# A change to a kernel

A Trainium2 kernel in raw Bass. Each change is traced through the code before it is run; then its result is given, and at the end why.

## The inputs

The reference program's inputs, by name, type and shape:

~~~text
x: float32 [8, 1024, 128]
adj: int32 [1024, 1024]
L0_gnn_Wq: float32 [128, 128]
L0_gnn_bq: float32 [128]
L0_gnn_Wk: float32 [128, 128]
L0_gnn_bk: float32 [128]
L0_gnn_Wv: float32 [128, 128]
L0_gnn_bv: float32 [128]
L0_gnn_Wo: float32 [128, 128]
L0_gnn_bo: float32 [128]
L0_gnn_gamma: float32 [128]
L0_gnn_beta: float32 [128]
L0_ffn_Wg: float32 [128, 8]
L0_ffn_bg: float32 [8]
L0_ffn_bias: float32 [8]
L0_ffn_W1: float32 [8, 128, 256]
L0_ffn_b1: float32 [8, 256]
L0_ffn_W2: float32 [8, 256, 128]
L0_ffn_b2: float32 [8, 128]
~~~

## The kernel

This version passes the check below. Parts that the changes do not touch are left out, as marked.

~~~python
from contextlib import ExitStack
import numpy as np
import concourse.bass as bass
from concourse import mybir
F32 = mybir.dt.float32
F32R = mybir.dt.float32r
BF16 = mybir.dt.bfloat16
I32 = mybir.dt.int32
ALU = mybir.AluOpType
ACT = mybir.ActivationFunctionType
AX = mybir.AxisListType
P = 128
B, N, D = 8, 1024, 128
H = 4
DH = D // H
TB = N // P
TILES = B * TB
QC = 512
NQ = N // QC
G = NQ * TB
E, HID = 8, 256
HC = HID // P
CH = B * N // QC
TC = QC // P
EPS = 1e-5
LOW = float(np.exp(np.float32(-10.0)))
HIGH = float(np.exp(np.float32(10.0)))
# ... lines 28 to 30 left out
STACK_DMAS = 2 * H * 4
FW_DMAS = 8
STQ_DMAS = H * 4
BEFORE_EXP = 14
TOP_STEPS = 22
# ... lines 36 to 41 left out
def build(nc, t):
    ctx = ExitStack()
    with ctx:
        def sb(name, shape, dt=F32, where=ctx):
            return where.enter_context(nc.sbuf_tensor(name, shape, dt))
        def sem(name):
# ... lines 48 to 56 stand in the diff
        wg = sb("wg", [P, E])
# ... lines 58 to 63 stand in the diff
        xn = sb("xn", [P, TB, D], F32, att)
        xT = sb("xT", [P, N], F32, att)
        stack += [[sb(f"stack_{n}1", [P, H, N], F32R, att) for n in "qk"]]
        bound = sb("bound", [P, TB, N], F32, att)
        probs = [sb(f"probs{i}", [P, H, QC], F32, att) for i in range(2)]
        xnb = [sb(f"xnb{i}", [P, TB, D], F32, att) for i in range(2)]
        v = [sb(f"v{i}", [P, TB, D], F32, att) for i in range(2)]
        lnden = sb("lnden", [P, QC], F32, att)
        rden = [sb(f"rden{i}", [P, QC], F32, att) for i in range(2)]
# ... lines 73 to 75 left out
        wT = [sb(f"wT_{n}", [P, D], F32, att) for n in "qkvo"]
        wraw = xT[:, 0:4 * D].rearrange("p (n d) -> p n d", n=4)
        bo_all = sb("bo_all", [P, D], F32, att)
        bo_row = lnden[:, 0:D]
# ... lines 80 to 87 left out
        adj_in = bound[:, :, :].bitcast(I32)
        adj01 = [p[:, :, :].bitcast(BF16) for p in probs]
        att.close()
        w1 = [sb(f"w1_{part}", [P, E, HC, P], F32R) for part in ("hi", "lo")]
# ... lines 92 to 120 stand in the diff
        sc = [ctx.enter_context(nc.psum_tensor(f"scores{i}", [P, 2, QC], F32)) for i in range(2)]
        pctx = [ctx.enter_context(nc.psum_tensor(f"pctx{i}", [P, QC], F32)) for i in range(2)]
        pden = ctx.enter_context(nc.psum_tensor("pden", [P, QC], F32))
        misc = ctx.enter_context(nc.psum_tensor("misc", [P, QC], F32))
        mask_banks = [sc[i][:, k, :].bitcast(BF16) for i in range(2) for k in range(2)]
        s_x0, s_x, s_adj, s_w, s_fw = (sem(f"s_{n}_loaded") for n in ("x0", "x", "adj", "w", "fw"))
        s_stk = [sem(f"s_stack{i}") for i in range(2)]
        s_stq = [sem(f"s_stack_q_end{i}") for i in range(2)]
        s_id0, s_id = sem("s_id0"), sem("s_ident")
        s_wT, s_wTe = sem("s_wT"), sem("s_wT_copied")
        s_bo, s_boe = sem("s_bo"), sem("s_bo_ready")
        s_a01, s_mT, s_mk = sem("s_adj01"), sem("s_maskT"), sem("s_bound")
# ... lines 133 to 137 left out
        s_S, s_e, s_p, s_U = sem("s_scores"), sem("s_exp"), sem("s_probs"), sem("s_pctx")
        s_den, s_ln, s_R, s_pc, s_add = (sem(f"s_{n}") for n in ("pden", "lnden", "rden", "part_ctx", "ctxs"))
        s_O, s_res = sem("s_oproj"), sem("s_res")
        s_st2, s_r2, s_ln2, s_x1 = sem("s_stats2"), sem("s_rstd2"), sem("s_ln2"), sem("s_x1")
        s_c1, s_c2 = sem("s_aggr1"), sem("s_aggr2")
        s_pick, s_r8 = sem("s_pick"), sem("s_rank8")
        s_wp = sem("s_weight_parts")
        s_c3, s_st3, s_r3, s_x2 = sem("s_aggr3"), sem("s_stats3"), sem("s_rstd3"), sem("s_x2")
        s_x2T, s_x2s, s_x2h, s_x2l = (sem(f"s_{n}") for n in ("x2T", "x2T_copied", "x2_upper", "x2_parts"))
        s_g, s_top, s_d2 = sem("s_gates"), sem("s_top2_steps"), sem("s_exp_difference")
        s_cTT, s_cT, s_cb = sem("s_combT"), sem("s_combT_copied"), sem("s_weight_spread")
# ... lines 149 to 158 left out
        def batches(eng, batch):
            in_pairs(eng, B, batch)
        def chunks(eng, chunk):
            in_pairs(eng, CH, chunk)
        first = lambda b: isinstance(b, int) and b == 0
        last = lambda b: isinstance(b, int) and b == B - 1
# ... lines 165 to 170 left out
        def _(sp):
# ... lines 172 to 175 left out
            for n, w in enumerate("qkv"):
                sp.dma_start(small[:, n:n + 1], t[f"L0_gnn_b{w}"].rearrange("(p a) -> p a", a=1)).then_inc(s_w, 16)
            for dst, name in ((gamma, "L0_gnn_gamma"), (beta, "L0_gnn_beta"), (bo_row, "L0_gnn_bo")):
                sp.dma_start(dst[:, :], t[name].partition_broadcast(P)).then_inc(s_w, 16)
            sp.dma_start(adj_in, t["adj"].rearrange("(j p) k -> p j k", p=P)).then_inc(s_adj, 16)
            sp.dma_start(xall[:, TB:, :], xv[:, TB:, :]).then_inc(s_x, 16)
            def stacks(p, half, par):
                if not (isinstance(p, int) and p < 2):
                    sp.wait_ge(s_S, (p - 1) * (2 * G))
                for n, cols, pieces, done in ((0, slice(0, QC), 1, s_stk), (1, slice(0, N), 3, s_stk),
                                              (0, slice(QC, N), 4, s_stq)):
                    for lower, written in enumerate((s_upper, s_lo)):
                        sp.wait_ge(written, p * 4 + pieces)
                        for g in ((lower, lower + 2) if n else (2 * lower, 2 * lower + 1)):
                            for h in range(H):
                                sp.dma_start(stack[par][n][DH * g:DH * (g + 1), h, cols].bitcast(F32),
                                             parts[n][lower][DH * h:DH * (h + 1), cols].bitcast(F32))\
                                    .then_inc(done[par], 16)
            def batch(b, half, par):
# ... lines 195 to 215 stand in the diff
            with sp.Fori(0, CH) as c:
                sp.wait_ge(s_oa, c + 1)
                sp.dma_start(ov[:, bass.ts(c, TC), :], xall[:, bass.ts(c, TC), :]).then_inc(s_o, 16)
            sp.wait_ge(s_o, CH * 16)
        @block.gpsimd
        def _(pool):
            pool.memset(ones[:, :], 1.0).then_inc(s_id0, 1)
            pool.memset(ident[:, :], 0.0).then_inc(s_id0, 1)
            pool.memset(identb[:, :], 0.0).then_inc(s_id0, 1)
            pool.memset(neghalf[:, :], -0.5).then_inc(s_id0, 1)
            pool.wait_ge(s_id0, 4)
            for m in (ident, identb):
                pool.affine_select(out=m[:, :], in_=m[:, :], compare_op=ALU.not_equal, fill=1.0, base=0,
                                   pattern=[[-1, P]], channel_multiplier=1).then_inc(s_id, 1)
            def rstd1_of(p):
                pool.wait_ge(s_st1, p + 1)
                pool.tensor_tensor(rstd1[:, :], mv1[:, :, 1], neghalf[:, 0:TB], ALU.pow).then_inc(s_r1, 1)
# ... lines 233 to 251 left out
            def norm2(b, qc, step):
                k = b * NQ + qc
                if step == 0:
                    pool.wait_ge(s_st2, k + 1)
                    pool.tensor_tensor(rstd2[:, :], mv2[:, qc, :, 1], neghalf[:, 0:TC], ALU.pow).then_inc(s_r2, 1)
                    pool.wait_ge(s_r2, k * 2 + 1)
                    pool.tensor_tensor(shift2[:, :], mv2[:, qc, :, 0], rstd2[:, :], ALU.mult).then_inc(s_r2, 1)
                elif step == 1:
                    wait_apart(pool, s_r2, k * 2 + 2)
                    for n in range(TC):
                        q = pool.tensor_scalar(res[qc][:, n, :], res[qc][:, n, :], rstd2[:, n:n + 1],
                                               shift2[:, n:n + 1], ALU.mult, ALU.add)
                    q.then_inc(s_ln2, 1)
                elif step == 2:
                    wait_apart(pool, s_ln2, k * 2 + 1)
                    pool.tensor_tensor(res[qc][:, :, :], res[qc][:, :, :],
                                       gamma[:, :].unsqueeze(1).to_broadcast([P, TC, D]), ALU.mult).then_inc(s_ln2, 1)
                else:
                    wait_apart(pool, s_ln2, k * 2 + 2)
                    xq = xall[:, bass.ds(b * TB + qc * TC, TC), :]
                    pool.tensor_tensor(xq, xq, res[qc][:, :, :], ALU.add).then_inc(s_x1, 1)
            def add_context(b, g):
                if g % TB == 0:
                    return
                pool.wait_ge(s_pc, b * G + g + 1)
                if not (first(b) and g == 1):
                    pool.wait_ge(s_add, b * ADDS + adds_to(g) - 1)
                pool.tensor_tensor(ctxs[g // TB][:, :], ctxs[g // TB][:, :], part_ctx[(adds_to(g) - 1) % 2][:, :],
                                   ALU.add).then_inc(s_add, 1)
            def into_parts(raw, parts, n):
                upper, lower = parts
                pool.tensor_scalar(upper, raw, 1.0, 0.0, ALU.mult, ALU.add).then_inc(s_wp, 1)
                pool.wait_ge(s_wp, 2 * n + 1)
                pool.tensor_tensor(lower, raw, upper.bitcast(F32), ALU.subtract).then_inc(s_wp, 1)
# ... lines 286 to 294 stand in the diff
                        rstd1_of(b + 1)
                    if g in (8, 9, 10, 11) and not last(b):
                        split(b + 1, g - 8)
                    if g >= 2:
                        add_context(b, g - 2)
                    elif not first(b):
                        add_context(b - 1, G - 2 + g)
                    if not first(b) and g in (0, 1, 3, 4):
                        norm2(b - 1, 0, (0, 1, 3, 4).index(g))
                    if not last(b):
                        if g == 6:
                            x_beta(b + 1)
                        if g == 7:
# ... lines 308 to 315 stand in the diff
            x_beta(0)
            for n in range(4):
                split(0, n)
# ... lines 319 to 346 stand in the diff
                    if not (isinstance(p, int) and p < 2):
                        wait_apart(pool, s_up, p * E - E)
                    pool.tensor_scalar(x2p[j][0][:, :], x2s[:, :], 1.0, 0.0, ALU.mult, ALU.add).then_inc(s_x2h, 1)
                else:
                    wait_apart(pool, s_x2h, p + 1)
                    pool.tensor_tensor(x2p[j][1][:, :], x2s[:, :], x2p[j][0][:, :].bitcast(F32), ALU.subtract)\
                        .then_inc(s_x2l, 1)
            def lower_hidden(c, e):
# ... lines 355 to 357 left out
                pool.tensor_tensor(hid[e % 2][1][:, 0, :], act_m[e % 2][:, 0, :], hid[e % 2][0][:, 0, :].bitcast(F32),
                                   ALU.subtract).then_inc(s_hl[0], 1)
            def chunk(c, half, par):
                for e in range(E):
                    if e >= 1:
                        lower_hidden(c, e - 1)
                    elif not first(c):
                        lower_hidden(c - 1, E - 1)
                    if not at_end(c):
                        if e == 0:
# ... lines 368 to 376 stand in the diff
        def _(pe):
            pe.wait_ge(s_w, 160)
            pe.wait_ge(s_id, 2)
            for n in range(4):
                q = pe.transpose(misc[:, P * n:P * (n + 1)], wraw[:, n, :], ident[:, :])
            q.then_inc(s_wT, 1)
            pe.wait_ge(s_wTe, 2)
            pe.matmul(misc[:, 0:D], rden[0][:, 0:P], wT[3][:, :], start=True, stop=True).then_inc(s_bo, 1)
            def mask():
                pe.wait_ge(s_a01, 1)
                for k in range(TB):
                    if k >= 4:
                        pe.wait_ge(s_mk, k - 3)
# ... lines 390 to 392 left out
                    q.then_inc(s_mT, 1)
                pe.wait_ge(s_mk, TB)
# ... lines 395 to 426 left out
            def oproj(b, qc, ahead):
                pe.wait_ge(s_add, b * ADDS + adds_to(TB * qc + TB - 1))
                if qc == 0:
                    if ahead:
                        pe.wait_ge(s_Ve, b * 2 + 4)
                    else:
# ... lines 433 to 438 stand in the diff
                q.then_inc(s_O, 1)
            def scores(b, half, par, g, u):
                qc, kt = g // TB, g % TB
                if g == 0 and u == 0:
                    pe.wait_ge(s_stk[par], half * (16 * STACK_DMAS) + 16 * STACK_DMAS)
                if g == TB and u == 0:
                    pe.wait_ge(s_stq[par], half * (16 * STQ_DMAS) + 16 * STQ_DMAS)
                if not (first(b) and g == 0):
                    pe.wait_ge(s_p, b * (2 * G) + 2 * g + u - 1)
# ... lines 448 to 451 left out
                q.then_inc(s_S, 1)
            def context(b, par, g):
# ... lines 454 to 456 left out
                if not (first(b) and g < 2):
                    pe.wait_ge(s_pc, b * G + g - 1)
# ... lines 459 to 461 left out
                q.then_inc(s_U, 1)
            def sums(b, g):
                pe.wait_ge(s_p, b * (2 * G) + 2 * g + 2)
                if not (first(b) and g == 0):
                    pe.wait_ge(s_ln, b * G + g)
                for h in range(H):
# ... lines 468 to 473 stand in the diff
                    if g >= 2:
                        context(b, par, g - 2)
                    elif not first(b):
                        context(b - 1, 1 - par, G - 2 + g)
                    scores(b, half, par, g, 1)
                    if g >= 1:
                        sums(b, g - 1)
                    elif not first(b):
                        sums(b - 1, G - 1)
                    if not last(b):
                        if g in (5, 6):
                            transposes(b + 1, g - 5)
                        if g in (7, 8, 9, 10):
                            qk(b + 1, g - 7)
                        if g in (11, 12):
                            vproj(b + 1, g - 11)
                    if g == 3 and not first(b):
# ... lines 491 to 496 stand in the diff
                qk(0, n)
            for c in range(2):
                vproj(0, c)
            mask()
            batches(pe, batch)
# ... lines 502 to 523 stand in the diff
                    pe.wait_ge(s_oa, p - 1)
                for n in range(TC):
                    q = pe.transpose(misc[0:2 * E, P * n:P * (n + 1)], comb2[:, n, :], ident[:, :])
                q.then_inc(s_cTT, 1)
            def turn_y(c, p):
                pe.wait_ge(s_ye, c + 1)
                if p is not None:
                    pe.wait_ge(s_top, p * TOP_STEPS + 1)
                else:
                    pe.wait_ge(s_cT, CH)
# ... lines 534 to 536 left out
            def up(c, par, e):
                if e == 0:
                    pe.wait_ge(s_x2l, c + 1)
# ... lines 540 to 568 left out
            def chunk(c, half, par):
                for e in range(E):
# ... lines 571 to 573 left out
                    if e >= 2:
                        down(c, par, e - 2)
                    elif not first(c):
# ... lines 577 to 582 stand in the diff
                        if e == 3:
                            gates(c + 1)
                    if e == 4 and not first(c):
# ... lines 586 to 594 stand in the diff
            chunks(pe, chunk)
            down(CH - 1, 1, E - 2)
            down(CH - 1, 1, E - 1)
# ... lines 598 to 600 left out
        def _(act):
# ... lines 602 to 614 left out
            def hi(p, half, par, n):
                act.wait_ge(s_QK, p * 4 + n + 1)
                if n == 0 and not first(p):
                    for done, dmas in ((s_stk, STACK_DMAS), (s_stq, STQ_DMAS)):
                        act.wait_ge(done[1 - par], half * (16 * dmas) + (16 * dmas if par else 0))
                which, c = QK_PIECES[n]
                act.activation(parts[which][1][:, QC * c:QC * (c + 1)].bitcast(F32), misc[:, :],
                               ACT.Identity, bias=small[:, which:which + 1]).then_inc(s_hi, 1)
            def vcopy(p, par, c):
                act.wait_ge(s_V, p * 2 + c + 1)
                act.activation(v[par][:, 4 * c:4 * c + 4, :], misc[:, :].rearrange("p (n d) -> p n d", n=4),
                               ACT.Copy).then_inc(s_Ve, 1)
            def exp(b, g):
                for u in range(2):
                    act.wait_ge(s_S, b * (2 * G) + 2 * g + u + 1)
                    act.activation(sc[u][:, :, :], sc[u][:, :, :], ACT.Exp, scale=SCALE).then_inc(s_e, 1)
            def one_over_sums(b, g):
                act.wait_ge(s_den, b * G + g + 1)
                if not (first(b) and g == 0):
                    act.wait_ge(s_R, b * G + g)
                act.activation(lnden[:, :], pden[:, :], ACT.Ln).then_inc(s_ln, 1)
                act.wait_ge(s_ln, b * G + g + 1)
# ... lines 637 to 642 stand in the diff
                        p, phalf, ppar = b + 1, half + (1 if par else 0), 1 - par
                        if g in (6, 7):
                            copies(p, g - 6)
                        if g in (8, 9, 10, 11):
# ... lines 647 to 652 stand in the diff
                            norm(b + 1, k)
                    if g >= 1:
                        one_over_sums(b, g - 1)
                    elif not first(b):
                        one_over_sums(b - 1, G - 1)
# ... lines 658 to 660 left out
            act.wait_ge(s_w, 160)
# ... lines 662 to 664 left out
                hi(0, 0, 0, n)
            for c in range(2):
# ... lines 667 to 678 stand in the diff
            def copy_comb(p, j):
                act.wait_ge(s_cTT, p + 1)
                if not (isinstance(p, int) and p < 2):
                    act.wait_ge(s_cb, p * E - E)
                act.activation(combT[j][:, :], misc[0:2 * E, :], ACT.Copy).then_inc(s_cT, 1)
            def copy_y(c):
# ... lines 685 to 687 left out
                act.activation(ysb[:, :], pden[:, :], ACT.Copy).then_inc(s_ye, 1)
# ... lines 689 to 695 left out
            def upper_hidden(c, e):
                if not (first(c) and e < 2):
                    act.wait_ge(s_dn, c * E + e - 1)
                for k in range(HC):
                    act.wait_ge(s_m, c * (E * HC) + HC * e + k + 1)
                    act.activation(hid[e % 2][0][:, k, :], act_m[e % 2][:, k, :], ACT.Copy).then_inc(s_hh, 1)
            def chunk(c, half, par):
                for e in range(E):
# ... lines 704 to 712 left out
                    relu(c, e)
                    if e >= 1:
# ... lines 715 to 721 stand in the diff
            upper_hidden(CH - 1, E - 1)
            copy_y(CH - 1)
        @block.vector
        def _(dve):
            def stats1(p, half):
                if half == 0 and not first(p):
                    dve.wait_ge(s_r1, p * 2)
                for n in range(half * TC, half * TC + TC):
                    q = dve.bn_stats(st1[:, n, :], xall[:, bass.ds(p * TB + n, 1), :])
                if half == 1:
                    q.then_inc(s_c1, 1)
            def aggregate1(p):
                wait_apart(dve, s_c1, p * 2 + 1)
                for n in range(TB):
                    q = dve.bn_aggr(mv1[:, n, :], st1[:, n, :])
                q.then_inc(s_c1, 1)
                dve.wait_ge(s_c1, p * 2 + 2)
                fixup(mv1[:, :, :], s_st1)
# ... lines 740 to 742 left out
            def probabilities(b, g):
                qc, kt = g // TB, g % TB
                if not (first(b) and g < 2):
                    dve.wait_ge(s_U, b * G + g - 1)
                for u in range(2):
                    dve.wait_ge(s_e, b * (2 * G) + 2 * g + u + 1)
                    mask = bound[:, kt, QC * qc:QC * (qc + 1)].unsqueeze(1).to_broadcast([P, 2, QC])
                    dve.scalar_tensor_tensor(out=probs[g % 2][:, 2 * u:2 * u + 2, :], in0=sc[u][:, :, :],
                                             scalar=LOW, in1=mask, op0=ALU.max, op1=ALU.min).then_inc(s_p, 1)
            def normalise(b, g):
                dve.wait_ge(s_U, b * G + g + 1)
                dve.wait_ge(s_R, b * G + g + 1)
                if g % TB == 0:
                    if not first(b):
                        dve.wait_ge(s_O, b * 2 + g // TB - 1)
                    out = ctxs[g // TB]
                else:
                    if not (first(b) and adds_to(g) <= 2):
                        dve.wait_ge(s_add, b * ADDS + adds_to(g) - 2)
                    out = part_ctx[(adds_to(g) - 1) % 2]
                dve.tensor_tensor(out[:, :], pctx[g % 2][:, :], rden[g % 2][:, :], ALU.mult).then_inc(s_pc, 1)
            def residual(b, par, qc):
                k = b * 2 + qc
                dve.wait_ge(s_O, k + 1)
                dve.wait_ge(s_xb, b * 2 + 2)
                if not first(b):
                    dve.wait_ge(s_x1, k - 1)
                dve.tensor_tensor(res[qc][:, :, :], misc[:, :].rearrange("p (n d) -> p n d", n=TC),
                                  xnb[par][:, TC * qc:TC * (qc + 1), :], ALU.add).then_inc(s_res, 1)
            def stats2(b, qc, half):
                k = b * 2 + qc
                if half == 0:
                    wait_apart(dve, s_res, k + 1)
                for n in (2 * half, 2 * half + 1):
                    q = dve.bn_stats(st2[:, qc, n, :], res[qc][:, n, :])
                if half == 1:
                    q.then_inc(s_c2, 1)
                    wait_apart(dve, s_c2, k * 2 + 1)
                    for n in range(TC):
                        q = dve.bn_aggr(mv2[:, qc, n, :], st2[:, qc, n, :])
# ... lines 783 to 839 stand in the diff
                    q = dve.bn_stats(st3[:, n, :], xall[:, bass.ds(p * TC + n, 1), :])
                q.then_inc(s_c3, 1)
            def aggregate3(p):
                wait_apart(dve, s_c3, p * 2 + 1)
                for n in range(TC):
                    q = dve.bn_aggr(mv3[:, n, :], st3[:, n, :])
                q.then_inc(s_c3, 1)
                dve.wait_ge(s_c3, p * 2 + 2)
                fixup(mv3[:, :, :], s_st3)
            def norm3(p):
                dve.wait_ge(s_r3, p * 2 + 2)
                if not first(p):
                    dve.wait_ge(s_x2T, p)
                for n in range(TC):
                    q = dve.tensor_scalar(x2[:, n, :], xall[:, bass.ds(p * TC + n, 1), :], rstd3[:, n:n + 1],
                                          shift3[:, n:n + 1], ALU.mult, ALU.add)
                q.then_inc(s_x2, 1)
# ... lines 857 to 860 left out
            def top2(p, i):
# ... lines 862 to 889 left out
                elif i == BEFORE_EXP + 1:
                    q = dve.reciprocal(top[:, 5, :], top[:, 5, :])
                elif i == BEFORE_EXP + 2:
                    q = dve.tensor_tensor(top[:, 4, :], top[:, 4, :], top[:, 5, :], ALU.mult)
                elif i == BEFORE_EXP + 3:
                    q = dve.tensor_tensor(one1[:, :, :], one1[:, :, :], per_expert(top[:, 5, :]), ALU.mult)
# ... lines 896 to 909 stand in the diff
                if k == 0 and not (first(c) and e < 2):
                    dve.wait_ge(s_hh, c * (E * HC) + HC * (e - 1))
# ... lines 912 to 916 left out
            def lower_hidden(c, e):
# ... lines 918 to 921 left out
                dve.tensor_tensor(hid[e % 2][1][:, 1, :], act_m[e % 2][:, 1, :], hid[e % 2][0][:, 1, :].bitcast(F32),
                                  ALU.subtract).then_inc(s_hl[1], 1)
# ... lines 924 to 928 left out
            def chunk(c, half, par):
# ... lines 930 to 933 left out
                for e in range(E):
                    if not at_end(c):
                        if e == 0:
                            stats3(c + 1)
                        if e == 2:
# ... lines 939 to 944 stand in the diff
                        if e == 0 and k == 0 and not at_end(c):
                            aggregate3(c + 1)
                        steps(e, 1 + k)
                    if e >= 1:
                        lower_hidden(c, e - 1)
# ... lines 950 to 966 stand in the diff
INPUTS = ["x", "adj"] + [f"L0_gnn_{n}" for n in ("Wq", "bq", "Wk", "bk", "Wv", "bv", "Wo", "bo", "gamma", "beta")] \
    + [f"L0_ffn_{n}" for n in ("Wg", "bg", "bias", "W1", "b1", "W2", "b2")]
# ... lines 969 to 981 left out
~~~

## The check

Each version is built for the chip and then run in the instruction-level simulator with its race detector on. The run must end, and the outputs must be finite and agree with the reference within bounds. A version can fail by a data race, a semaphore race, a deadlock, NaN or inf, wrong values, a read of memory that it has not written, or a refusal by the build. The simulator fills memory that was never written with NaN and refuses most reads of bytes that still belong to an earlier tile.

## Change 1, to the kernel above

~~~diff
--- before.py
+++ after.py
@@ -48,9 +48,9 @@
             return ctx.enter_context(nc.semaphore(name))
         ident = sb("ident", [P, P])
         identb = sb("identb", [P, P], BF16)
-        ones = sb("ones", [P, P])
+        ones = sb("ones", [P, DH])
         xall = sb("xall", [P, TILES, D])
-        neghalf = sb("neghalf", [P, TILES])
+        neghalf = sb("neghalf", [P, TB])
         small = sb("small", [P, 4])
         gamma = sb("gamma", [P, D])
         beta = sb("beta", [P, D])
@@ -58,6 +58,14 @@
         gbias = sb("gbias", [P, E])
         gbias2 = sb("gbias2", [P, E])
         b1 = sb("b1", [P, E, HC])
+        st3 = sb("st3", [P, TC, 6])
+        mv3 = sb("mv3", [P, TC, 2])
+        rstd3 = sb("rstd3", [P, TC])
+        shift3 = sb("shift3", [P, TC])
+        rank8 = sb("rank8", [P, E])
+        one1 = sb("one1", [P, TC, E])
+        one2 = sb("one2", [P, TC, E])
+        top = sb("top", [P, 6, TC])
         att = ExitStack()
         stack = [[sb(f"stack_{n}{i}", [P, H, N], F32R, att) for n in "qk"] for i in range(1)]
         parts = [[sb(f"part_{n}{s}", [P, N], F32R, att) for s in ("hi", "lo")] for n in "qk"]
@@ -92,29 +100,22 @@
         w2 = [sb(f"w2_{part}", [P, E, HC, D], F32R) for part in ("hi", "lo")]
         b2 = [sb(f"b2_{part}", [2 * E, D], F32R) for part in ("hi", "lo")]
         pick = sb("pick", [2 * E, E, P], F32R)
+        ysb = sb("ysb", [P, QC])
+        b2_raw = sb("b2_raw", [2 * E, D])
+        comb2 = sb("comb2", [P, TC, 2 * E])
+        logit = sb("logit", [P, TC, E])
+        eq = sb("eq", [P, TC, E])
         raw = ExitStack()
         w1_raw = sb("w1_raw", [P, E, HC, P], F32, raw)
         w2_raw = sb("w2_raw", [P, E, HC, D], F32, raw)
-        b2_raw = sb("b2_raw", [2 * E, D], F32, raw)
         raw.close()
         x2 = sb("x2", [P, TC, D])
         x2s = sb("x2s", [P, QC])
         x2p = [[sb(f"x2_{part}{i}", [P, QC], F32R) for part in ("hi", "lo")] for i in range(2)]
-        st3 = sb("st3", [P, TC, 6])
-        mv3 = sb("mv3", [P, TC, 2])
-        rstd3 = sb("rstd3", [P, TC])
-        shift3 = sb("shift3", [P, TC])
-        logit = sb("logit", [P, TC, E])
-        rank8 = sb("rank8", [P, E])
-        eq = sb("eq", [P, TC, E])
-        one1 = sb("one1", [P, TC, E])
-        one2 = sb("one2", [P, TC, E])
-        top = sb("top", [P, 6, TC])
-        comb = sb("comb", [P, TC, E])
-        comb2 = sb("comb2", [P, TC, 2 * E])
+        raw = ExitStack()
+        pick_raw = sb("pick_raw", [2 * E, E, P], F32, raw)
+        raw.close()
         combT = [sb(f"combT{i}", [2 * E, QC], F32R) for i in range(2)]
-        ysb = sb("ysb", [P, QC])
-        pick_raw = sb("pick_raw", [2 * E, E, P])
         act_r = [sb(f"relu{i}", [P, HC, QC]) for i in range(2)]
         act_m = [sb(f"weighted{i}", [P, HC, QC]) for i in range(2)]
         hid = [[sb(f"hid_{part}{i}", [P, HC, QC], F32R) for part in ("hi", "lo")] for i in range(2)]
@@ -195,21 +196,21 @@
                 if not last(b):
                     stacks(b + 1, half + (1 if par else 0), 1 - par)
                     return
-                for done, dmas in ((s_stk, STACK_DMAS), (s_stq, STQ_DMAS)):
-                    sp.wait_ge(done[par], B // 2 * (16 * dmas))
+                sp.wait_ge(s_stk[par], B // 2 * (16 * STACK_DMAS))
                 sp.wait_ge(s_Ve, B * 2)
                 sp.wait_ge(s_xb, B * 2)
                 sp.dma_start(w1_raw[:, :, :, :].rearrange("p e c d -> p e (c d)"),
                              t["L0_ffn_W1"].rearrange("e d f -> d e f")).then_inc(s_fw, 16)
                 sp.dma_start(w2_raw[:, :, :, :],
                              t["L0_ffn_W2"].rearrange("e (c p) d -> p e c d", p=P)).then_inc(s_fw, 16)
-                for k in range(2):
-                    sp.dma_start(b2_raw[E * k:E * (k + 1), :], t["L0_ffn_b2"]).then_inc(s_fw, 16)
                 sp.dma_start(b1[:, :, :], t["L0_ffn_b1"].rearrange("e (c p) -> p e c", p=P),
                              allow_slow_non_contiguous=True).then_inc(s_fw, 16)
                 sp.dma_start(wg[:, :], t["L0_ffn_Wg"]).then_inc(s_fw, 16)
                 sp.dma_start(gbias[:, :], t["L0_ffn_bg"].partition_broadcast(P)).then_inc(s_fw, 16)
                 sp.dma_start(gbias2[:, :], t["L0_ffn_bias"].partition_broadcast(P)).then_inc(s_fw, 16)
+                sp.wait_ge(s_stq[par], B // 2 * (16 * STQ_DMAS))
+                for k in range(2):
+                    sp.dma_start(b2_raw[E * k:E * (k + 1), :], t["L0_ffn_b2"]).then_inc(s_fw, 16)
             stacks(0, 0, 0)
             batches(sp, batch)
             ov = t["out"].rearrange("b (n p) d -> p (b n) d", p=P)
@@ -286,9 +287,29 @@
             def weight_parts(n):
                 if n == 0:
                     pool.wait_ge(s_fw, FW_DMAS * 16)
+                    pool.wait_ge(s_S, (B - 1) * (2 * G))
                 experts = slice(2 * (n % 4), 2 * (n % 4) + 2)
                 raw, w = ((w1_raw, w1), (w2_raw, w2))[n // 4]
                 into_parts(raw[:, experts, :, :], [part[:, experts, :, :] for part in w], n)
+            def pick_rows(step):
+                if step == 0:
+                    pool.memset(pick_raw[:, :, :], 0.0).then_inc(s_pick, 1)
+                elif step < 3:
+                    pool.wait_ge(s_pick, step)
+                    pool.affine_select(out=pick_raw[:, :, :], in_=pick_raw[:, :, :], compare_op=ALU.not_equal,
+                                       fill=1.0, base=-E * (step - 1), pattern=[[-1, E], [0, P]],
+                                       channel_multiplier=1).then_inc(s_pick, 1)
+                else:
+                    pool.wait_ge(s_pick, 3)
+                    pool.tensor_scalar(pick[:, :, :], pick_raw[:, :, :], 1.0, 0.0, ALU.mult, ALU.add)\
+                        .then_inc(s_pick, 1)
+            def norm3(p):
+                pool.wait_ge(s_st3, p + 1)
+                if not first(p):
+                    pool.wait_ge(s_x2, p)
+                pool.tensor_tensor(rstd3[:, :], mv3[:, :, 1], neghalf[:, 0:TC], ALU.pow).then_inc(s_r3, 1)
+                pool.wait_ge(s_r3, p * 2 + 1)
+                pool.tensor_tensor(shift3[:, :], mv3[:, :, 0], rstd3[:, :], ALU.mult).then_inc(s_r3, 1)
             def batch(b, half, par):
                 for g in range(G):
                     if g == 2 and not last(b):
@@ -308,8 +329,14 @@
                             xn_bias(b + 1, 1 - par)
                     if not first(b) and g in (10, 12, 13, 14):
                         norm2(b - 1, 1, (10, 12, 13, 14).index(g))
-                    if last(b) and g >= TB:
-                        weight_parts(g - TB)
+                    if last(b):
+                        if 3 <= g < 11:
+                            weight_parts(g - 3)
+                        if g == 11:
+                            into_parts(b2_raw[:, :], [part[:, :] for part in b2], TB)
+                            norm3(0)
+                        if 12 <= g:
+                            pick_rows(g - 12)
             pool.wait_ge(s_x0, 16)
             pool.wait_ge(s_w, 160)
             rstd1_of(0)
@@ -319,28 +346,6 @@
             pool.wait_ge(s_boe, 1)
             xn_bias(0, 0)
             batches(pool, batch)
-            for g in (G - 2, G - 1):
-                add_context(B - 1, g)
-            for qc in range(NQ):
-                for n in range(4):
-                    norm2(B - 1, qc, n)
-            into_parts(b2_raw[:, :], [part[:, :] for part in b2], TB)
-            pool.wait_ge(s_U, B * G)
-            pool.wait_ge(s_res, B * NQ)
-            pool.memset(pick_raw[:, :, :], 0.0).then_inc(s_pick, 1)
-            for k in range(2):
-                pool.wait_ge(s_pick, k + 1)
-                pool.affine_select(out=pick_raw[:, :, :], in_=pick_raw[:, :, :], compare_op=ALU.not_equal, fill=1.0,
-                                   base=-E * k, pattern=[[-1, E], [0, P]], channel_multiplier=1).then_inc(s_pick, 1)
-            pool.wait_ge(s_pick, 3)
-            pool.tensor_scalar(pick[:, :, :], pick_raw[:, :, :], 1.0, 0.0, ALU.mult, ALU.add).then_inc(s_pick, 1)
-            def norm3(p):
-                pool.wait_ge(s_st3, p + 1)
-                if not first(p):
-                    pool.wait_ge(s_x2, p)
-                pool.tensor_tensor(rstd3[:, :], mv3[:, :, 1], neghalf[:, 0:TC], ALU.pow).then_inc(s_r3, 1)
-                pool.wait_ge(s_r3, p * 2 + 1)
-                pool.tensor_tensor(shift3[:, :], mv3[:, :, 0], rstd3[:, :], ALU.mult).then_inc(s_r3, 1)
             def x2_parts(p, j, lower):
                 if not lower:
                     wait_apart(pool, s_x2s, p + 1)
@@ -368,9 +373,14 @@
                             norm3(c + 1)
                         if e in (3, 4):
                             x2_parts(c + 1, 1 - par, e - 3)
-            norm3(0)
+                    if first(c) and e >= 4:
+                        norm2(B - 1, 1, e - 4)
+            add_context(B - 1, G - 2)
             for k in range(2):
                 x2_parts(0, 0, k)
+            add_context(B - 1, G - 1)
+            for n in range(4):
+                norm2(B - 1, 0, n)
             chunks(pool, chunk)
             lower_hidden(CH - 1, E - 1)
         @block.tensor
@@ -433,6 +443,8 @@
                         pe.wait_ge(s_res, b * 2)
                 else:
                     pe.wait_ge(s_res, b * 2 + 1)
+                    if last(b):
+                        pe.wait_ge(s_cT, 1)
                 for n in range(TC):
                     q = pe.matmul(misc[:, P * n:P * (n + 1)], ctxs[qc][:, P * n:P * (n + 1)], wT[3][:, :],
                                   start=True, stop=True)
@@ -468,6 +480,24 @@
                     q = pe.matmul(pden[DH * h:DH * (h + 1), :], ones[:, 0:DH], probs[g % 2][:, h, :],
                                   start=True, stop=True)
                 q.then_inc(s_den, 1)
+            def turn_x2(p):
+                pe.wait_ge(s_x2, p + 1)
+                if first(p):
+                    pe.wait_ge(s_res, B * NQ - 1)
+                else:
+                    pe.wait_ge(s_cT, p)
+                    pe.wait_ge(s_res, B * NQ)
+                for n in range(TC):
+                    q = pe.transpose(misc[:, P * n:P * (n + 1)], x2[:, n, :], ident[:, :])
+                q.then_inc(s_x2T, 1)
+            def gates(p):
+                if first(p):
+                    pe.wait_ge(s_fw, FW_DMAS * 16)
+                pe.wait_ge(s_x2s, p + 1)
+                for n in range(TC):
+                    q = pe.matmul(misc[:, E * n:E * (n + 1)], x2s[:, P * n:P * (n + 1)], wg[:, :],
+                                  start=True, stop=True)
+                q.then_inc(s_g, 1)
             def batch(b, half, par):
                 for g in range(G):
                     scores(b, half, par, g, 0)
@@ -491,6 +521,10 @@
                         oproj(b - 1, 1, False)
                     if g == 13:
                         oproj(b, 0, not last(b))
+                    if g == 14 and last(b):
+                        turn_x2(0)
+                    if g == 15 and last(b):
+                        gates(0)
             for c in range(2):
                 transposes(0, c)
             for n in range(4):
@@ -502,22 +536,6 @@
             context(B - 1, 1, G - 2)
             sums(B - 1, G - 1)
             context(B - 1, 1, G - 1)
-            oproj(B - 1, 1, False)
-            def turn_x2(p):
-                pe.wait_ge(s_x2, p + 1)
-                if first(p):
-                    pe.wait_ge(s_res, B * NQ)
-                else:
-                    pe.wait_ge(s_cT, p)
-                for n in range(TC):
-                    q = pe.transpose(misc[:, P * n:P * (n + 1)], x2[:, n, :], ident[:, :])
-                q.then_inc(s_x2T, 1)
-            def gates(p):
-                pe.wait_ge(s_x2s, p + 1)
-                for n in range(TC):
-                    q = pe.matmul(misc[:, E * n:E * (n + 1)], x2s[:, P * n:P * (n + 1)], wg[:, :],
-                                  start=True, stop=True)
-                q.then_inc(s_g, 1)
             def turn_comb(p):
                 pe.wait_ge(s_top, (p + 1) * TOP_STEPS)
                 if not (isinstance(p, int) and p < 2):
@@ -577,6 +595,8 @@
                         down(c - 1, 1 - par, E - 2 + e)
                     if e == 0:
                         spread_weight(c, par, e)
+                    if e == 1 and first(c):
+                        oproj(B - 1, 1, False)
                     if not at_end(c):
                         if e == 2:
                             turn_x2(c + 1)
@@ -586,9 +606,6 @@
                         turn_y(c - 1, None if at_end(c) else c + 1)
                     if e == 7 and not at_end(c):
                         turn_comb(c + 1)
-            pe.wait_ge(s_fw, FW_DMAS * 16)
-            turn_x2(0)
-            gates(0)
             turn_comb(0)
             pe.wait_ge(s_wp, 18)
             pe.wait_ge(s_pick, 4)
@@ -637,6 +654,12 @@
                 if not (first(b) and g < 2):
                     act.wait_ge(s_pc, b * G + g - 1)
                 act.activation(rden[g % 2][:, :], lnden[:, :], ACT.Exp, scale=-1.0).then_inc(s_R, 1)
+            def copy_x2(p):
+                act.wait_ge(s_x2T, p + 1)
+                if not first(p):
+                    act.wait_ge(s_g, p)
+                    act.wait_ge(s_x2l, p)
+                act.activation(x2s[:, :], misc[:, :], ACT.Copy).then_inc(s_x2s, 1)
             def batch(b, half, par):
                 for g in range(G):
                     if not last(b):
@@ -647,6 +670,8 @@
                             hi(p, phalf, ppar, g - 8)
                         if g in (12, 13):
                             vcopy(p, ppar, g - 12)
+                    if last(b) and g == 15:
+                        copy_x2(0)
                     exp(b, g)
                     if not last(b):
                         for k in {3: (0,), 4: (1,), 5: (2, 3)}.get(g, ()):
@@ -667,12 +692,6 @@
                 vcopy(0, 0, c)
             batches(act, batch)
             one_over_sums(B - 1, G - 1)
-            def copy_x2(p):
-                act.wait_ge(s_x2T, p + 1)
-                if not first(p):
-                    act.wait_ge(s_g, p)
-                    act.wait_ge(s_x2l, p)
-                act.activation(x2s[:, :], misc[:, :], ACT.Copy).then_inc(s_x2s, 1)
             def exp_difference(p):
                 act.wait_ge(s_top, p * TOP_STEPS + BEFORE_EXP)
                 act.activation(top[:, 4, :], top[:, 3, :], ACT.Exp).then_inc(s_d2, 1)
@@ -715,7 +734,6 @@
                         upper_hidden(c, e - 1)
                     elif not first(c):
                         upper_hidden(c - 1, E - 1)
-            copy_x2(0)
             exp_difference(0)
             copy_comb(0, 0)
             chunks(act, chunk)
@@ -783,57 +801,8 @@
                     q.then_inc(s_c2, 1)
                     dve.wait_ge(s_c2, k * 2 + 2)
                     fixup(mv2[:, qc, :, :], s_st2)
-            def batch(b, half, par):
-                for g in range(G):
-                    if g == 2 and not last(b):
-                        aggregate1(b + 1)
-                    if g == 4 and not first(b):
-                        residual(b - 1, 1 - par, 1)
-                    if g == 14:
-                        residual(b, par, 0)
-                    probabilities(b, g)
-                    if g >= 2:
-                        normalise(b, g - 2)
-                    elif not first(b):
-                        normalise(b - 1, G - 2 + g)
-                    if g in (0, 1) and not last(b):
-                        if first(b) and g == 0:
-                            dve.wait_ge(s_x, 16)
-                        stats1(b + 1, g)
-                    if g in (8, 9) and not first(b):
-                        stats2(b - 1, 1, g - 8)
-                    if g in (14, 15):
-                        stats2(b, 0, g - 14)
-            dve.wait_ge(s_x0, 16)
-            stats1(0, 0)
-            stats1(0, 1)
-            aggregate1(0)
-            dve.wait_ge(s_w, 160)
-            dve.wait_ge(s_id0, 4)
-            dve.tensor_scalar(rden[0][:, 0:P], ones[:, :], small[:, 2:3], float(TB), ALU.mult, ALU.mult)\
-                .then_inc(s_wTe, 1)
-            dve.wait_ge(s_wT, 1)
-            for n in range(4):
-                q = dve.tensor_copy(wT[n][:, :], misc[:, P * n:P * (n + 1)])
-            q.then_inc(s_wTe, 1)
-            dve.wait_ge(s_bo, 1)
-            dve.tensor_tensor(bo_all[:, :], misc[:, 0:D], bo_row[:, :], ALU.add).then_inc(s_boe, 1)
-            dve.wait_ge(s_adj, 16)
-            for j in range(TB):
-                q = dve.tensor_scalar(adj01[j // 4][:, j % 4, :], adj_in[:, j, :], 0, None, ALU.not_equal)
-            q.then_inc(s_a01, 1)
-            dve.wait_ge(s_a01, 1)
-            for k in range(TB):
-                dve.wait_ge(s_mT, k + 1)
-                dve.tensor_scalar(bound[:, k, :], mask_banks[k % 4], HIGH, LOW, ALU.mult, ALU.max).then_inc(s_mk, 1)
-            dve.wait_ge(s_mk, TB)
-            batches(dve, batch)
-            normalise(B - 1, G - 2)
-            normalise(B - 1, G - 1)
-            residual(B - 1, 1, 1)
-            stats2(B - 1, 1, 0)
-            stats2(B - 1, 1, 1)
             def stats3(p):
+                dve.wait_ge(s_x1, 1 if first(p) else 2 if isinstance(p, int) and p == 1 else B * NQ)
                 if not first(p):
                     dve.wait_ge(s_r3, p * 2)
                 for n in range(TC):
@@ -896,14 +865,74 @@
                 elif i == BEFORE_EXP + 4:
                     q = dve.tensor_tensor(one2[:, :, :], one2[:, :, :], per_expert(top[:, 4, :]), ALU.mult)
                 elif i == BEFORE_EXP + 5:
-                    q = dve.tensor_tensor(comb[:, :, :], one1[:, :, :], one2[:, :, :], ALU.add)
+                    q = dve.tensor_tensor(eq[:, :, :], one1[:, :, :], one2[:, :, :], ALU.add)
                 elif i == BEFORE_EXP + 6:
                     if not first(p):
                         dve.wait_ge(s_cTT, p)
-                    q = dve.tensor_scalar(comb2[:, :, 0:E].bitcast(F32R), comb[:, :, :], 1.0, None, ALU.mult)
+                    q = dve.tensor_scalar(comb2[:, :, 0:E].bitcast(F32R), eq[:, :, :], 1.0, None, ALU.mult)
                 else:
-                    q = dve.tensor_tensor(comb2[:, :, E:], comb[:, :, :], comb2[:, :, 0:E], ALU.subtract)
+                    q = dve.tensor_tensor(comb2[:, :, E:], eq[:, :, :], comb2[:, :, 0:E], ALU.subtract)
                 q.then_inc(s_top, 1)
+            def batch(b, half, par):
+                for g in range(G):
+                    if g == 2 and not last(b):
+                        aggregate1(b + 1)
+                    if g == 4 and not first(b):
+                        residual(b - 1, 1 - par, 1)
+                    if g == 14:
+                        residual(b, par, 0)
+                    probabilities(b, g)
+                    if g >= 2:
+                        normalise(b, g - 2)
+                    elif not first(b):
+                        normalise(b - 1, G - 2 + g)
+                    if g in (0, 1) and not last(b):
+                        if first(b) and g == 0:
+                            dve.wait_ge(s_x, 16)
+                        stats1(b + 1, g)
+                    if g in (8, 9) and not first(b):
+                        stats2(b - 1, 1, g - 8)
+                    if g in (14, 15):
+                        stats2(b, 0, g - 14)
+                    if last(b):
+                        if g == 10:
+                            stats3(0)
+                            aggregate3(0)
+                        if g == 13:
+                            norm3(0)
+            for e in range(E):
+                q = dve.memset(rank8[:, e:e + 1], float(E - e))
+            q.then_inc(s_r8, 1)
+            dve.wait_ge(s_r8, 1)
+            dve.wait_ge(s_x0, 16)
+            stats1(0, 0)
+            stats1(0, 1)
+            aggregate1(0)
+            dve.wait_ge(s_w, 160)
+            dve.wait_ge(s_id0, 4)
+            dve.tensor_scalar(rden[0][:, 0:P], ones[:, 0:1].to_broadcast([P, P]), small[:, 2:3], float(TB), ALU.mult, ALU.mult)\
+                .then_inc(s_wTe, 1)
+            dve.wait_ge(s_wT, 1)
+            for n in range(4):
+                q = dve.tensor_copy(wT[n][:, :], misc[:, P * n:P * (n + 1)])
+            q.then_inc(s_wTe, 1)
+            dve.wait_ge(s_bo, 1)
+            dve.tensor_tensor(bo_all[:, :], misc[:, 0:D], bo_row[:, :], ALU.add).then_inc(s_boe, 1)
+            dve.wait_ge(s_adj, 16)
+            for j in range(TB):
+                q = dve.tensor_scalar(adj01[j // 4][:, j % 4, :], adj_in[:, j, :], 0, None, ALU.not_equal)
+            q.then_inc(s_a01, 1)
+            dve.wait_ge(s_a01, 1)
+            for k in range(TB):
+                dve.wait_ge(s_mT, k + 1)
+                dve.tensor_scalar(bound[:, k, :], mask_banks[k % 4], HIGH, LOW, ALU.mult, ALU.max).then_inc(s_mk, 1)
+            dve.wait_ge(s_mk, TB)
+            batches(dve, batch)
+            normalise(B - 1, G - 2)
+            for i in range(TOP_STEPS):
+                if i == BEFORE_EXP:
+                    normalise(B - 1, G - 1)
+                top2(0, i)
             def weighted(c, e, k):
                 if k == 0:
                     dve.wait_ge(s_cb, c * E + e + 1)
@@ -939,6 +968,10 @@
                             norm3(c + 1)
                     if e == 5 and not first(c):
                         add_y(c - 1)
+                    if e == 2 and first(c):
+                        residual(B - 1, 1, 1)
+                    if e in (2, 3) and first(c):
+                        stats2(B - 1, 1, e - 2)
                     steps(e, 0)
                     for k in range(HC):
                         weighted(c, e, k)
@@ -950,17 +983,6 @@
                     elif not first(c):
                         lower_hidden(c - 1, E - 1)
                     steps(e, 3)
-            dve.wait_ge(s_x1, B * NQ)
-            dve.wait_ge(s_fw, FW_DMAS * 16)
-            for e in range(E):
-                q = dve.memset(rank8[:, e:e + 1], float(E - e))
-            q.then_inc(s_r8, 1)
-            dve.wait_ge(s_r8, 1)
-            stats3(0)
-            aggregate3(0)
-            norm3(0)
-            for i in range(TOP_STEPS):
-                top2(0, i)
             chunks(dve, chunk)
             lower_hidden(CH - 1, E - 1)
             add_y(CH - 1)
~~~

### Trace

1. The diff, in order.
 - `ones` shrinks to [P,32] and `neghalf` to [P,8].
 - st3, mv3, rstd3, shift3, rank8, one1, one2 and top move ahead of `att`.
 - ysb, b2_raw, comb2, logit and eq move ahead of the raw weights; `comb` is dropped for `eq`.
 - `pick_raw` goes into a raw ExitStack that closes just before `combT`.
 - SP: `s_stq` is awaited only before the b2_raw DMAs.
 - Pool: weight parts at g=3..10 of the last batch, b2 parts and `norm3(0)` at g=11, `pick_rows` at g=12..15. The tail is replaced by adds, x2_parts and norm2.
 - PE: `turn_x2(0)` and `gates(0)` at g=14 and 15; `oproj(B-1,1)` in chunk 0 at e=1.
 - ACT: `copy_x2(0)` at g=15.
 - DVE: stats3/aggregate3/norm3 of chunk 0 at g=10 and 13, top2(0) after the batches, residual and stats2 in chunk 0.

2. Persistent space. Added: 96+32+16+16+32+128+128+96 = 544 bytes. Removed: 384+224 = 608. Net -64. The readers `ones[:, 0:DH]`, `ones[:, 0:1].to_broadcast`, `neghalf[:, 0:TB]` and `[:, 0:TC]` stay in range.

3. Layout from the start of `att`.
 - Before closing: stack[0] 0–32K, parts 32–48K (q 32–40K, k 40–48K), xn 48–52K, xT 52–56K, stack[1] 56–88K.
 - After closing: w1 0–16K, w2 16–32K, then b2 1K, pick 4K, ysb 2K, b2_raw 512, comb2 256, logit 128 and eq 128, which end at exactly 40K.
 - w1_raw is 40–48K and w2_raw 48–56K. After they are released: x2 40–42K, x2s 42–44K, x2p 44–52K, pick_raw 52–56K.
 - pick_raw is released too, so combT[0] is 52–54K and combT[1] 54–56K. act_r, act_m and hid fill 56–88K.

4. Do the raw loads overwrite live data? w1_raw covers the k parts, which `s_stk[par]` at 4 full rounds releases. w2_raw covers xn and xT, released by `s_Ve` 16 and `s_xb` 16. b2_raw covers q parts and follows `sp.wait_ge(s_stq[par], ...)`. The DMAs number 6+2 = 8 = FW_DMAS.

5. Does w1/w2 overwrite stack[0] too early? Batch 7 has par 1 and uses stack[1]. `pool.wait_ge(s_S, (B - 1) * (2 * G))` is 7*32 = 224, every score of batch 6. Ordered.

6. x2 over w1_raw. DVE `norm3(0)` waits for s_r3 at 2, which Pool raises at g=11. Before that, `into_parts(..., TB)` waits for s_wp 17, which takes all 16 increments of parts 0..7. ACT's x2s write follows x2 through s_x2 and s_x2T. Pool's own x2p writes come later in its order. Ordered.

7. Cycle check in the last batch.
 - Pool at g=11 waits s_st3 1, from DVE g=10, whose `stats3(0)` needs only s_x1 1.
 - DVE g=13 waits s_r3 2; Pool reaches it after the add for g=9, and that needs DVE's normalise(9) at DVE g=11.
 - PE g=14 waits s_x2 1 (DVE g=13) and s_res 15 (DVE g=14, before its probabilities). That residual waits s_O 15 from PE g=13.
 - ACT g=15 waits s_x2T; PE g=15 runs `scores` and `sums(14)`, which need no exp of g=15, then gates waits s_x2s.
 No cycle.

8. misc. turn_x2(0) follows residual(7,0) by s_res 15. gates follows the ACT copy. turn_comb(0) follows s_top 22. oproj(7,1) waits s_cT 1, and turn_x2(1) waits s_cT 1 and s_res 16. Each handover is covered.

9. Chunk 0. PE e=1 oproj needs 14 adds of batch 7, which Pool issues before its chunks. DVE e=2 residual waits s_O 16 and s_x1 14. Pool's norm2(7,1) starts at e=4 after DVE e=3's stats. `stats3(1)` waits s_x1 2, the later ones 16, reached in Pool's chunk 0. No cycle appears in the printed lines.

10. pick_raw against combT. Pool's step 3 at g=15 reads `pick_raw[:, :, :]`, partitions 0..15, 52–56K. ACT's `copy_comb(0, 0)` writes `combT[0]`, partitions 0..15, 52–54K. What orders the read before the write? copy_comb waits only `s_cTT` 1, since `p < 2` skips s_cb. s_cTT comes from turn_comb(0), which waits only s_top 22. The wait `pe.wait_ge(s_pick, 4)` is issued after `turn_comb(0)`, so it does not precede that increment.

11. Can s_top carry Pool's progress? DVE runs normalise(7,15) between top2 steps 13 and 14. It waits s_add at 7*ADDS + adds_to(15) - 2. There is no add for g=0 or 8, so adds_to(15) is 14 and the wait is for add 12 of the batch, that of g=13.
 Pool makes that add at g=15 through `add_context(b, g - 2)`, which stands before `pick_rows(g - 12)` in the same trip. So the edge covers the memset and both selects (g=12..14) but stops one instruction short of step 3. normalise(14) waits for less.

12. Other paths to ACT. `exp_difference(0)` waits on s_top. `one_over_sums(7,15)` waits on s_den, s_R, s_ln and s_pc, and the s_pc value is that of normalise(13), older still. copy_x2(0) reaches Pool only through s_r3 of g=11. PE's tail, context(14), sums(15), context(15), waits on DVE and ACT. The Trainium skill's architecture page says engines run in parallel and synchronise only through semaphores, so later issue or the duration of 22 steps is no ordering. Some top2 lines are left out (862–889); the printed purpose of those steps gives no Pool handover of pick_raw.

13. Is the overlap genuine in partitions? Both tensors start at the same address, `[2 * E, ...]` each, with 2 KiB in common. Step 3 reads every column of pick_raw. A write-after-read conflict is therefore unordered.

14. Remaining places. Probabilities, pctx and pden are finished before PE's FFN work, because top2's last steps follow normalise(15). `eq` as the combined weight is rewritten only by later DVE steps. rank8 is filled and awaited at the start.

15. Weighing. Deadlock, space and values look closed. The one open access is ACT's combT[0] write over Pool's last read of pick_raw. In time the read very likely ends first, so values would come out right, but no semaphore orders the pair. The forecast is a data race report, with the doubt resting on left-out lines.

Verdict before the run: it fails with a data race (chance of passing: 24 in 100).

### Result

The version failed with a data race.

~~~text
RaceCondition: Single-core race (core 0)
WRITE(combT0) without proper synchronization with prior op READ(pick_raw) which is Pool instruction #353, but this WRITE is only synchronized with Pool instructions through #352.
Prior Instruction I-1029 :  PL TensorScalarPtr wait:S[s_pick]>=3 out=[dt.float32r@pick_set:[[1024, 16], [1, 1024]]] in=[dt.float32@pick_raw_set:[[1024, 16], [1, 1024]], 1, 0] op0=AluOpType.mult reverse0=False op1=AluOpType.add reverse1=False apply_transpose=False is_tensor_scalar_addr=False is_scalar_tensor_tensor=False is_tensor_tensor_scan=False negate_second_output=False  update:S[s_pick]++1
Current Instruction I-4895 : ACT Activation wait:S[s_combT]>=1 out=[dt.float32r@combT0_set:[[512, 16], [1, 512]]] in=[dt.float32@misc_set:[[512, 16], [1, 512]], 0, 1, 0] func=ActivationFunctionType.Copy  update:S[s_combT_copied]++1
~~~

## Trying a fix

Steps 10 and 11 found this: Pool #353 is step 3 of `pick_rows`, reading `pick_raw`, and #352 the second select. The ACT write is `copy_comb(0, 0)`. It lacks an edge from #353; a wait for `s_pick` at 4 there supplies it and keeps the overlay.

~~~diff
--- before.py
+++ after.py
@@ -736,4 +736,5 @@
                         upper_hidden(c - 1, E - 1)
             exp_difference(0)
+            act.wait_ge(s_pick, 4)
             copy_comb(0, 0)
             chunks(act, chunk)
~~~

The fourth `s_pick` increment belongs to the conversion that reads `pick_raw`, so ACT cannot write `combT[0]` earlier, and `combT[1]` follows in ACT's order. Pool makes all four increments by g=15 without needing `copy_comb(0, 0)`, so no cycle arises; no later increment exists, and no space changes. The doubt is a second race in chunk 0 that this stop hid, perhaps around left-out lines; a pass is likelier. Chance of passing: 80 in 100.

The patched version passed the check.

The run confirms that the direct wait removes the reported race and that no further fault was hidden from the check; the patched version was not run on a chip. The patch cures the fault and keeps the overlay. It gives up only the chance for this copy to precede Pool's last read. Moving PE's `s_pick` wait ahead of `turn_comb(0)` would be another place, not run. The call that writes `combT[1]` is in left-out lines. One name in the try is wrong: Pool #352 is not the second select, which is issued at g=14. At g=15 `add_context(b, g - 2)` issues the add of g=13 between that select and step 3, so #352 is that add, the one whose `s_add` increment `normalise(B - 1, G - 1)` waits for, as step 11 has it.

## Why change 1 failed

The Trainium skill's architecture page gives the rule: engines are ordered only by semaphores, and unsynchronised access to shared memory is a real hazard. Before the change `pick_raw` shared no space with `combT`. A chip is exposed too: a late Pool read would put comb weights into `pick`. This was not run on a chip.

The trace in hindsight. The forecast was right, and steps 10 and 11 decided it. Recounted: 544 bytes added, 608 removed; b2 through eq make 8192 bytes and end at 40K; add 12 of the batch is g=13. Two steps are worded too widely, without effect on the forecast. Step 12's "only through s_r3 of g=11" leaves out older edges, such as `s_add` through `oproj(B - 1, 0)` behind `s_res` 15. Step 14's "PE's FFN work" holds only from `turn_comb(0)` on: `turn_x2(0)` and `gates(0)` run at g=14 and 15, though they write only `misc`. The allocations step 3 places are printed, but that released space is handed out again from its start rests on the allocator, which is not shown; step 11 rests on left-out `adds_to` and `top2` lines; the message confirms the overlap and the ordering limit. The patched version, which adds only the wait, leaves no further fault the check reports. That the read "very likely ends first" is a guess, not run.

To carry over. When a change lets a scratch buffer's space be reused by a later tensor, follow the new tensor's first write on each engine back through its semaphores to every engine's last access, read or write, to the shared bytes. An edge that reaches only an earlier instruction on that engine does not cover the last access.
